# A change to a kernel

A Trainium2 kernel in raw Bass. Each change is traced through the code before it is run; then its result is given, and at the end why.

## The inputs

The reference program's inputs, by name, type and shape:

~~~text
x: float32 [16, 128, 256]
ctx_1024: float32 [16, 128, 256]
mask_BxS2_ff1: float32 [16, 128]
L0_xattn_Wq: float32 [256, 256]
L0_xattn_bq: float32 [256]
L0_xattn_Wk: float32 [256, 256]
L0_xattn_bk: float32 [256]
L0_xattn_Wv: float32 [256, 256]
L0_xattn_bv: float32 [256]
L0_xattn_Wo: float32 [256, 256]
L0_xattn_bo: float32 [256]
L0_ffn_Wr: float32 [256, 8]
L0_ffn_rb: float32 [8]
L0_ffn_W1: float32 [8, 256, 512]
L0_ffn_W2: float32 [8, 512, 256]
L0_ffn_W3: float32 [8, 256, 512]
L0_ffn_Ws1: float32 [256, 512]
L0_ffn_Ws2: float32 [512, 256]
L0_ffn_Ws3: float32 [256, 512]
L1_xattn_Wq: float32 [256, 256]
L1_xattn_bq: float32 [256]
L1_xattn_Wk: float32 [256, 256]
L1_xattn_bk: float32 [256]
L1_xattn_Wv: float32 [256, 256]
L1_xattn_bv: float32 [256]
L1_xattn_Wo: float32 [256, 256]
L1_xattn_bo: float32 [256]
L1_ffn_router_weight: float32 [16, 256]
L1_ffn_e_bias: float32 [16]
L1_ffn_gate_w: float32 [16, 128, 256]
L1_ffn_up_w: float32 [16, 128, 256]
L1_ffn_down_w: float32 [16, 256, 128]
L1_ffn_sh_gate_w: float32 [256, 256]
L1_ffn_sh_up_w: float32 [256, 256]
L1_ffn_sh_down_w: float32 [256, 256]
~~~

## The kernel

This version passes the check below. Parts that the changes do not touch are left out, as marked.

~~~python
from contextlib import ExitStack
import numpy as np
import concourse.bass as bass
from concourse import mybir
B, S, D = 16, 128, 256
HEADS, HD = 16, 16
P = 128
KT = D // P
BLK = 4
NBLK = B // BLK
TOK = B * S
N = BLK * S
# ... lines 13 to 18 stand in the diff
EPS = 1e-5
LOGIT_SCALE = 1.0 / 16.0
ROUTE_SCALE = 2.5
TILE = 256
TILES = (TOK * TOP0 + E0 * (TILE - 1)) // TILE
XW = D + 2
SHARED = UNITS - 2
BIG = 3.3895313892515355e38
def program(nc, x, ctxT, maskrow, tab_in, ident_in, aw, ab, arow, rw, rrow, fw, sort_in, empty_in, sorted_x, summed, out):
# ... lines 28 to 33 left out
    with ctx:
        def sb(stack, name, shape, dt):
            return stack.enter_context(nc.sbuf_tensor(name, shape, dt))
        def sem(name):
            return ctx.enter_context(nc.semaphore(name))
# ... lines 39 to 44 left out
        ident = sb(ctx, "ident", [P, P], F32)
# ... lines 46 to 53 left out
        rope_tab = sb(ctx, "rope_tab", [P, 2, 2, S], F32)
# ... lines 55 to 59 left out
        pick_col = sb(ctx, "pick_col", [P, GRP], F32)
        first_col = sb(ctx, "first_col", [P, 1], F32)
        mask_col = sb(ctx, "mask_col", [P, B], F32)
        mask_b = sb(ctx, "mask_b", [P, B * S], BF16)
        bias_col = [sb(ctx, f"bias_col{l}", [P, 8], F32) for l in range(2)]
        bv_row = [sb(ctx, f"bv_row{l}", [P, D], F32) for l in range(2)]
# ... lines 66 to 70 left out
        EW = E1 + 8
        logit = sb(ctx, "logit", [P, B, E1], F32)
        score = sb(ctx, "score", [P, B, EW], F32)
# ... lines 74 to 79 left out
        at = ExitStack()
        ctx_raw = sb(at, "ctx_raw", [P, KT, N], F32)
        ctx_hi = sb(at, "ctx_hi", [P, KT, N], F32R)
        ctx_lo = sb(at, "ctx_lo", [P, KT, N], F32R)
        aw_hi = sb(at, "aw_hi", [P, 3, KT, D], F32R)
        aw_out = sb(at, "aw_out", [P, KT, D], F32)
        aw_lo = sb(at, "aw_lo", [P, 3, KT, D], F32R)
        aw_pad = sb(at, "aw_pad", [P, KT * D], F32)
        k_full = sb(at, "k_full", [P, 2, KT, N], F32)
# ... lines 89 to 95 stand in the diff
        pick = sb(at, "pick", [P, GRP, P], BF16)
        low_f = sb(at, "low_f", [P, 2, NG, GRP], F32)
        low_rest = sb(at, "low_rest", [P, 2, NG, GRP], F32)
# ... lines 99 to 108 stand in the diff
        aw_raw = sb(at, "aw_raw", [P, 2, KT * D], F32)
        at.close()
        ft = ExitStack()
        w_raw = sb(ft, "w_raw", [P, 4, 1536], F32)
# ... lines 113 to 121 left out
        act_sb = sb(ft, "act_sb", [P, 2, N], F32)
        hid = sb(ft, "hid", [P, 2, N], F32)
        xn_all = sb(ft, "xn_all", [P, B, XW], F32)
        hid_hi = sb(ft, "hid_hi", [P, 2, 2, N], F32R)
        hid_lo = sb(ft, "hid_lo", [P, 2, 2, N], F32R)
# ... lines 127 to 145 left out
        bank = [ctx.enter_context(nc.psum_tensor(f"bank{i}", [P, 512], F32)) for i in range(8)]
# ... lines 147 to 157 left out
        s_wsplit = [sem(f"s_route_split{l}") for l in range(2)]
        def stage_sems(names, l):
            return {n: sem(f"{n}_{l}") for n in names}
# ... lines 161 to 168 stand in the diff
        RT = {n: sem(n) for n in ("rprod", "rT", "rturn", "rcopy", "rfun_in", "rfun")}
        TS = stage_sems(["const_in", "const", "pick", "rank", "idx", "scatter", "tlabel", "w_in0", "w_in1",
                         "w_in2", "w_in3", "w_hi", "w_lo",
# ... lines 172 to 184 left out
        OUT_FROM = [5, 3]
# ... lines 186 to 202 left out
        def slot_bank(l, m, item):
            for pair in PLAN[l].values():
                if (m, item) in pair:
                    return 4 + pair.index((m, item))
# ... lines 207 to 213 stand in the diff
            return it * STEPS + ls
        def tile_no(it, ls, j, J):
            return it * (STEPS * J) + (ls * J + j)
# ... lines 217 to 222 left out
        def router_rows(l, n):
            return xs[0:2 * NE[l], n % 2].rearrange("p c d -> p (c d)")[:, 0:N]
# ... lines 225 to 228 left out
        def _(sp):
# ... lines 230 to 232 left out
            sp.dma_start(ctx_raw[:], ctxT[:, :, 0:N]).then_inc(AT[0]["ctx_in"], 16)
            sp.dma_start(aw_raw[:, 0, :], aw[0][:, W_FROM[0][W_ORDER[0][0]], :]).then_inc(AT[0]["aw_in0"], 16)
            load_x(0)
            sp.dma_start(ident[:], ident_in).then_inc(s_ident, 16)
            sp.dma_start(aw_raw[:, 1, :], aw[0][:, W_FROM[0][W_ORDER[0][1]], :]).then_inc(AT[0]["aw_in1"], 16)
# ... lines 238 to 240 left out
            sp.dma_start(bv_row[0][:], arow[0][0:1, :].to_broadcast([P, D])).then_inc(s_bv, 16)
            load_x(2)
            load_x(3)
            def later_constants():
                sp.dma_start(mask_col[:], maskrow.rearrange("o (b t) -> (o t) b", t=S),
                             allow_slow_non_contiguous=True).then_inc(s_in, 16)
                sp.dma_start(bo_row[0][:], arow[0][1:2, :].to_broadcast([P, D])).then_inc(s_in, 16)
                sp.dma_start(bias_col[1][:], ab[1]).then_inc(s_in, 16)
                sp.dma_start(bv_row[1][:], arow[1][0:1, :].to_broadcast([P, D])).then_inc(s_in, 16)
                sp.dma_start(bo_row[1][:], arow[1][1:2, :].to_broadcast([P, D])).then_inc(s_in, 16)
                for l in range(2):
                    sp.dma_start(route_w[l][:], rw[l]).then_inc(s_in, 16)
                    sp.dma_start(route_b[l][:], rrow[l].to_broadcast([P, NE[l]])).then_inc(s_in, 16)
            for l in range(2):
                a, f, J = AT[l], FF[l], JT[l]
                if l > 0:
                    sp.wait_ge(TS["w_lo"], 2 * TILES - 2)
                    sp.dma_start(ctx_raw[:], ctxT[:, :, 0:N]).then_inc(a["ctx_in"], 16)
                    sp.wait_ge(TS["ycopy"], TILES)
                for i, w in enumerate(W_ORDER[l]):
                    if l == 0 and i < 2:
                        continue
# ... lines 263 to 269 stand in the diff
                    for q in range(2):
                        sp.wait_ge(TS[f"y_out{q}"], 32 * ((TILES + 1 - q) // 2))
                    for n in range(NBLK):
                        src = summed[1 + N * n:1 + N * (n + 1), :].rearrange("(b s) d -> s b d", s=S)
                        sp.dma_start(xn_all[:, BLK * n:BLK * (n + 1), 0:D], src).then_inc(s_x[n], 16)
                if l == 0:
                    later_constants()
                for n in range(l, NBLK - 1):
                    sp.wait_ge(a["ctx_lo"], n + 1)
                    sp.dma_start(ctx_raw[:], ctxT[:, :, n * N + N:n * N + 2 * N]).then_inc(a["ctx_in"], 16)
                if l == 0:
                    sp.dma_start(empty_row[:], empty_in).then_inc(TS["const_in"], 16)
                    sp.wait_ge(TS["const_in"], 16)
                    for c in range(2):
                        dst = sorted_x.rearrange("(t c p) d -> c p t d", c=2, p=P)[c]
                        src = empty_row[:, c, :].unsqueeze(1).to_broadcast([P, TILES, XW])
                        sp.dma_start(dst, src).then_inc(TS["const_in"], 16)
                    dst = summed[1:1 + TOK + TILE, :].rearrange("(p r) d -> p r d", p=P)
                    src = empty_row[:, 0, 0:D].unsqueeze(1).to_broadcast([P, (TOK + TILE) // P, D])
                    sp.dma_start(dst, src).then_inc(TS["const_in"], 16)
# ... lines 290 to 293 left out
                if l == 0:
# ... lines 295 to 311 left out
                    sp.dma_start(mask_f[:], maskrow.to_broadcast([P, TOK])).then_inc(s_mask, 16)
                    with sp.Fori(0, PAIRS - 1) as pair:
                        tile_x(pair + 1, 0)
                        tile_x(pair + 1, 1)
# ... lines 316 to 318 left out
                with sp.Fori(1, HALF) as it:
                    for par in range(2):
                        sp.wait_ge(f["w_lo"], it * 2 + par - 1)
                        src = fw[l][ds(it * 2 + par, 1), :, :].rearrange("u p c -> p (u c)")
                        sp.dma_start(w_raw[:, par, 0:768 * J], src).then_inc(f[f"w_in{par}"], 16)
# ... lines 324 to 329 left out
        def _(pool):
            def add_bias(m, n, bo, a):
                pool.wait_ge(LN["ln_xn"], 4 * (NBLK * m + n) + 4)
                rows = xres[:, BLK * n:BLK * (n + 1), :]
                nc.gpsimd.tensor_tensor(rows, rows, bo[:].unsqueeze(1).to_broadcast([P, BLK, D]),
                                        ALU.add).then_inc(a["xbo"], 1)
# ... lines 336 to 413 left out
            for l in range(2):
# ... lines 415 to 425 left out
                def three_parts(b):
                    pool.wait_ge(a["max"], NG * (b + 1))
                    if b >= 2:
                        pool.wait_ge(a["lowT"], b - 1)
                    parts = low_col[:, b % 2, :].rearrange("p (r c) -> p r c", r=NG)
                    hi, mid, lo = (parts[:, :, GRP * k:GRP * (k + 1)] for k in range(3))
                    full, rest = low_f[:, b % 2], low_rest[:, b % 2]
                    nc.gpsimd.tensor_copy(hi, full).then_inc(a["low3"], 1)
                    pool.wait_ge(a["low3"], 4 * b + 1)
                    nc.gpsimd.tensor_tensor(rest, full, hi, ALU.subtract).then_inc(a["low3"], 1)
                    pool.wait_ge(a["low3"], 4 * b + 2)
                    nc.gpsimd.tensor_copy(mid, rest).then_inc(a["low3"], 1)
                    pool.wait_ge(a["low3"], 4 * b + 3)
# ... lines 439 to 447 stand in the diff
                    pool.wait_ge(a["aw_hi"], 3)
                    nc.gpsimd.tensor_tensor(aw_lo[:, V_W].rearrange("p k d -> p (k d)"), aw_raw[:, 0, :],
                                            aw_hi[:, V_W].rearrange("p k d -> p (k d)").bitcast(F32),
# ... lines 451 to 455 left out
                for b in range(B):
# ... lines 457 to 474 left out
                    if b == 12:
                        pool.wait_ge(a["turn"], 12)
# ... lines 477 to 479 left out
                pool.wait_ge(a["turn"], B)
# ... lines 481 to 489 left out
        def _(act):
# ... lines 491 to 496 left out
            def normal(m, n):
                act.wait_ge(LN["ln_rstd"], 2 * (NBLK * m + n) + 2)
                for t in range(BLK):
                    dst = xn_all[:, BLK * n + t, 0:D] if m % 2 else xn[:, n % 2, t, :]
                    nc.scalar.activation(dst, xres[:, BLK * n + t, :], ACT.Identity, bias=shift[:, n, t:t + 1],
                                         scale=rstd[:, n, t:t + 1]).then_inc(LN["ln_xn"], 1)
            def high(m, n, halves=range(KT)):
                for k in halves:
                    act.wait_ge(LN["ln_T"], 2 * (NBLK * m + n) + k + 1)
                    nc.scalar.activation(xT_hi[:, k, N * n:N * (n + 1)], bank[ln_bank(m, n, k)][:],
                                         ACT.Copy).then_inc(LN["ln_hi"], 1)
            def router_copy(l, n):
# ... lines 509 to 512 left out
                nc.scalar.activation(router_rows(l, n), bank[router_bank(n)][rows, :],
                                     ACT.Copy).then_inc(RT["rT"], 1)
            def tile_weights_high(it, s):
# ... lines 516 to 520 left out
                nc.scalar.activation(w_hi4[s][:], w_raw4[s], ACT.Copy).then_inc(TS["w_hi"], 1)
            def tile_rows_high(it, q):
# ... lines 523 to 525 left out
                nc.scalar.activation(xsT_hi[:, q].rearrange("p k t -> p (k t)"), bank[4][:], ACT.Copy).then_inc(TS["xhi"], 1)
            def tile_out(it, q):
# ... lines 528 to 531 left out
                for c in range(2):
                    w = tile_w[:, j, c:c + 1] if isinstance(it, int) else tile_w[:, ds(j, 1), c]
                    last = nc.scalar.activation(y_sb[:, q, c, :], bank[5 + q][:, D * c:D * (c + 1)], ACT.Copy, scale=w)
                last.then_inc(TS["ycopy"], 1)
            def tile_step(it, s, ahead, more, first):
# ... lines 537 to 543 left out
                nc.scalar.activation(hid_hi[:, s % 2, 0, :], hid[:, s % 2, :],
                                     ACT.Copy).then_inc(TS["hhi"], 1)
# ... lines 546 to 558 left out
            def hidden_high(f, J, it, ls, j, first):
# ... lines 560 to 562 left out
                nc.scalar.activation(hid_hi[:, ls % 2, j, :], hid[:, (ls * J + j) % 2, :],
                                     ACT.Copy).then_inc(f["hhi"], 1)
# ... lines 565 to 572 left out
            for l in range(2):
                a, f, J = AT[l], FF[l], JT[l]
                def weights_high(steps):
                    for i in steps:
                        act.wait_ge(a[f"aw_in{i % 2}"], 16 * (i // 2 + 1))
                        nc.scalar.activation(aw_hi[:, W_ORDER[l][i]].rearrange("p k d -> p (k d)"), aw_raw[:, i % 2, :],
                                             ACT.Copy).then_inc(a["aw_hi"], 1)
                def context_high(m):
# ... lines 581 to 583 left out
                    nc.scalar.activation(ctx_hi[:], ctx_raw[:], ACT.Copy).then_inc(a["ctx_hi"], 1)
                def unit_out(m, item):
                    u = unit_no(l, m, item)
                    if l == 0:
                        if item in (Q0, Q1):
                            act.wait_ge(a["rot"], 2 * m + (u % 2) + 1)
                            for h in range(2):
                                nc.scalar.activation(q_half[:, m % 2, u % 2, h, :], qk[:, u % 2, :], ACT.Copy,
# ... lines 592 to 596 left out
                    src = bank[unit_bank(l, m, item)][:]
                    if item in (K0, K1):
                        nc.scalar.activation(k_full[:, m % 2, u % 2, :], src, ACT.Identity,
                                             bias=bias_col[1][:, u % 2:u % 2 + 1]).then_inc(a["kk"], 1)
                    else:
                        for h in range(2):
                            nc.scalar.activation(q_half[:, m % 2, 1, h, :], src, ACT.Identity, bias=q_bias[:, h:h + 1],
                                                 scale=quarter_col[:, h:h + 1]).then_inc(a["q1set"], 1)
                def raw_out(m, item):
# ... lines 606 to 609 left out
                    nc.scalar.activation(unit_raw[:, u % 2, :], bank[unit_bank(l, m, item)][:],
                                         ACT.Copy).then_inc(a["raw"], 1)
                def low_copy(b):
                    act.wait_ge(a["lowT"], b + 1)
                    nc.scalar.activation(low_row[:, b % 2, :], bank[low_bank(l, b)][:, 0:P], ACT.Copy).then_inc(a["lowcopy"], 1)
                def exponential(b, r):
# ... lines 616 to 628 stand in the diff
                        if b in ((3, 5), (1, 4))[l]:
                            normal(2 * l, 2 + b // 4)
                        if b in (14, 15):
# ... lines 632 to 641 stand in the diff
                        exponential(b, 3)
                        for m, item in items_of(l, b):
                            if l == 1 and item in (K0, K1, Q0, Q1):
                                unit_out(m, item)
# ... lines 646 to 655 left out
                        if l == 0 and b == 0:
                            deviation(0, 2)
                            deviation(0, 3)
                        if b == 12:
# ... lines 660 to 669 stand in the diff
                    root_table()
                    context_high(0)
                    weights_high([0])
                    deviation(0, 0)
# ... lines 674 to 709 left out
                E = NE[l]
                def logits():
                    act.wait_ge(RT["rturn"], NBLK * (l + 1))
                    prods = bank[7][:, 0:B * 2 * E].rearrange("p (b c e) -> p b c e", b=B, c=2)
                    nc.scalar.activation(logit[:, :, 0:E], prods[:, :, 0, :], ACT.Copy,
# ... lines 715 to 743 left out
                if l == 0:
# ... lines 745 to 751 left out
                    left = TILES % 2
# ... lines 753 to 763 left out
        def _(dve):
# ... lines 765 to 770 left out
            def scales(m, n):
                dve.wait_ge(LN["ln_std"], (NBLK * m + n) + 1)
                nc.vector.reciprocal(rstd[:, n, :], std[:, n, :]).then_inc(LN["ln_rstd"], 1)
# ... lines 774 to 776 left out
            def low(m, n, halves=range(KT)):
                for k in halves:
                    dve.wait_ge(LN["ln_hi"], 2 * (NBLK * m + n) + k + 1)
                    cols = slice(N * n, N * (n + 1))
                    nc.vector.tensor_tensor(xT_lo[:, k, cols], bank[ln_bank(m, n, k)][:],
                                            xT_hi[:, k, cols].bitcast(F32), ALU.subtract).then_inc(LN["ln_lo"], 1)
            def route(l, f):
                E, K = NE[l], TOPS[l]
# ... lines 785 to 802 left out
                else:
# ... lines 804 to 808 left out
                    best, pair = r1[0][:], r1[1][:]
# ... lines 810 to 837 left out
                for t in range(B):
                    V.match_replace(taken[:, t, 0:W], top8[:, t, :], score[:, t, 0:W], 3e38).then_inc(f["route"], 1)
# ... lines 840 to 843 left out
                if l == 0:
                    V.memset(pick_bf[:, B, :], 0.0).then_inc(TS["pick"], 1)
                    V.tensor_copy(pick_bf[:, 0:B, :], a0).then_inc(TS["pick"], 1)
                    yield
                    dve.wait_ge(TS["rank"], 1)
                    V.tensor_copy(rank_sb[:], bank[7][:, 256:256 + (B + 1) * E]).then_inc(TS["pick"], 1)
# ... lines 850 to 854 left out
                    dve.wait_ge(TS["pick"], 3)
# ... lines 856 to 880 left out
            def sort_tokens(V, link, picked):
                E = E0
# ... lines 883 to 972 left out
            def picks():
# ... lines 974 to 976 left out
                strips = ident[:].rearrange("p (r c) -> p r c", r=NG)
                nc.vector.tensor_reduce(pick_col[:], strips[:, :, 0:3 * GRP].rearrange("p r (k h) -> p h r k", k=3), AX.XY,
                                        ALU.add).then_inc(s_cols, 1)
                nc.vector.tensor_reduce(first_col[:], strips[:, :, 0], AX.X, ALU.add).then_inc(s_cols, 1)
                dve.wait_ge(s_cols, 3)
                nc.vector.tensor_scalar(quarter_col[:], half_col[:], 0.25, None, ALU.mult).then_inc(s_cols, 1)
                nc.vector.tensor_copy(first_row[:], first_col[:].to_broadcast([P, P])).then_inc(s_cols, 1)
                dve.wait_ge(s_cols, 5)
            def pick_rows():
                nc.vector.tensor_copy(ident_bf[:], ident[:]).then_inc(s_picks, 1)
                nc.vector.tensor_copy(pick[:], pick_col[:].unsqueeze(2).to_broadcast([P, GRP, P])).then_inc(s_picks, 1)
            for l in range(2):
# ... lines 989 to 997 left out
                def unit_build(m, item):
# ... lines 999 to 1003 left out
                    src = bank[unit_bank(l, m, item)]
                    if l == 1:
                        for h in range(2):
                            nc.vector.tensor_scalar(q_half[:, m % 2, 0, h, :], src[:], bias_col[1][:, 2:3],
# ... lines 1008 to 1014 left out
                    flat = src[:]
# ... lines 1016 to 1018 left out
                    for c, dst in enumerate((qk, rope_b)):
                        nc.vector.scalar_tensor_tensor(
                            out=dst[:, r].rearrange("p (b s) -> p b s", b=BLK),
                            in0=flat.rearrange("p (b s) -> p b s", b=BLK),
                            scalar=bias_col[0][:, 2 * q + r:2 * q + r + 1],
                            in1=rope_tab[:, int(q), c].unsqueeze(1).to_broadcast([P, BLK, S]),
# ... lines 1025 to 1027 left out
                def values(m, item):
                    h = (V0, V1).index(item)
                    if m == 0:
                        dve.wait_ge(a["vset"], 2)
# ... lines 1032 to 1040 stand in the diff
                        values(m, item)
                    elif item in (X0, X1):
                        low(2 * l, m, [(X0, X1).index(item)])
                    else:
# ... lines 1045 to 1049 left out
                def lowest(b):
                    if b >= 2:
                        dve.wait_ge(a["low3"], 4 * (b - 1))
                    for r in range(NG):
                        dve.wait_ge(a["score"], b + 1)
                        nc.vector.tensor_reduce(low_f[:, b % 2, r, :],
# ... lines 1056 to 1067 stand in the diff
                    dve.wait_ge(a["wo"], b + 1)
                    nc.vector.tensor_tensor(xres[:, b, :], bank[wo_bank(b)][:, 0:D], xres[:, b, :],
                                            ALU.add).then_inc(a["xadd"], 1)
                def next_statistics(n):
                    dve.wait_ge(a["xadd"], BLK * (n + 1))
                    statistics(2 * l + 1, n)
                def attend():
                    for b in range(B):
# ... lines 1076 to 1082 left out
                            scales(0, 2)
                            scales(0, 3)
                        if b in (10, 11):
                            next_statistics(b - 10)
# ... lines 1087 to 1107 stand in the diff
                    dve.wait_ge(s_x[0], 16)
                    statistics(0, 0)
                    scales(0, 0)
                    picks()
# ... lines 1112 to 1114 left out
                    low(0, 0)
# ... lines 1116 to 1125 left out
                    low(0, 1)
# ... lines 1127 to 1129 left out
                else:
# ... lines 1131 to 1142 left out
                    low(2, 0)
# ... lines 1144 to 1149 left out
                    low(2, 1)
# ... lines 1151 to 1156 left out
                low(2 * l + 1, 1)
                low(2 * l + 1, 2)
# ... lines 1159 to 1182 left out
                if l == 0:
# ... lines 1184 to 1193 left out
                    left = TILES % 2
# ... lines 1195 to 1206 left out
        def _(pe):
            def rows_turned(m, n, k):
                pe.wait_ge(LN["ln_xn"], 4 * (NBLK * m + n) + 4)
                for t in range(BLK):
                    src = xn_all[:, BLK * n + t, 0:D] if m % 2 else xn[:, n % 2, t, :]
                    last = nc.tensor.transpose(bank[ln_bank(m, n, k)][:, P * t:P * (t + 1)],
                                               src[:, P * k:P * (k + 1)], ident[:])
                last.then_inc(LN["ln_T"], 1)
            def products(dst, left, right, finish=True):
# ... lines 1216 to 1218 left out
                for i, (lh, rh) in enumerate(pairs):
                    last = nc.tensor.matmul(dst, lh, rh, start=(i == 0), stop=(i == len(pairs) - 1))
                return last
            def up(l, f, J, it, ls, first, js=None):
# ... lines 1223 to 1225 left out
                for j in js or range(J):
# ... lines 1227 to 1229 left out
                    for c in range(2):
# ... lines 1231 to 1233 left out
                        last = products(bank[2 * r + c][:], (w(w_hi), w(w_lo)),
                                        (lambda k: xT_hi[:, k, cols], lambda k: xT_lo[:, k, cols]))
                    last.then_inc(f["up"], 1)
            def down(f, J, it, ls, first):
# ... lines 1238 to 1241 left out
                for sub in range(BLK):
# ... lines 1243 to 1249 left out
                    dst = bank[4 + 2 * (ls % 2) + sub // 2][:, D * (sub % 2):D * (sub % 2 + 1)]
                    for i, (h, w) in enumerate(pairs):
                        last = nc.tensor.matmul(dst, h, w, start=(i == 0), stop=(i == len(pairs) - 1))
                    if sub % 2:
                        last.then_inc(f["y"], 1)
            def ranks():
                pe.wait_ge(TS["const"], 2)
                pe.wait_ge(TS["pick"], 2)
                dst = bank[7][:, 256:256 + (B + 1) * E0]
                nc.tensor.matmul(dst, before_bf[:], pick_bf[:].rearrange("p b e -> p (b e)"), start=True, stop=False)
                for b in range(B):
                    last = nc.tensor.matmul(dst.rearrange("p (b e) -> p b e", e=E0)[:, b + 1:B + 1, :], ones_bf[:],
                                            pick_bf[:, b, :].unsqueeze(1).to_broadcast([P, B - b, E0]),
                                            start=False, stop=(b == B - 1))
                last.then_inc(TS["rank"], 1)
            def tile_turn(it, q):
# ... lines 1266 to 1269 left out
                for k in range(KT):
                    for c in range(2):
                        last = nc.tensor.transpose(bank[4][:, TILE * k + P * c:TILE * k + P * (c + 1)],
                                                   xs[:, q, c, P * k:P * (k + 1)], ident[:])
                last.then_inc(TS["xT"], 1)
            def tile_up(it, s, first):
# ... lines 1276 to 1281 left out
                for c in range(2):
                    for j in range(2):
                        def w(part):
                            return lambda k: part[s][:, (c * KT + k) * 2 * P + P * j:(c * KT + k) * 2 * P + P * (j + 1)]
                        last = products(bank[2 * (s % 2) + c][:, TILE * j:TILE * (j + 1)], (w(w_hi4), w(w_lo4)),
                                        (lambda k: xsT_hi[:, q, k, :], lambda k: xsT_lo[:, q, k, :]))
                last.then_inc(TS["up"], 1)
            def tile_down(it, s, first):
# ... lines 1290 to 1299 left out
                for i, (c, left, right) in enumerate(todo):
                    last = nc.tensor.matmul(bank[5 + q][:, D * c:D * (c + 1)], left, right,
                                            start=(h == 0 and i == 0), stop=(h == 1 and i == len(todo) - 1))
                last.then_inc(TS["down"], 1)
# ... lines 1304 to 1309 left out
            def router_turn(l, n):
                E = NE[l]
                pe.wait_ge(RT["rT"], NBLK * l + n + 1)
                for t in range(BLK):
                    at_col = 2 * E * (BLK * n + t)
                    last = nc.tensor.transpose(bank[7][:, at_col:at_col + 2 * E],
                                               router_rows(l, n)[:, P * t:P * (t + 1)], ident[0:2 * E, 0:2 * E])
                last.then_inc(RT["rturn"], 1)
# ... lines 1318 to 1328 left out
            for l in range(2):
                a, f, J = AT[l], FF[l], JT[l]
                def unit(m, item):
# ... lines 1332 to 1338 left out
                    else:
                        pe.wait_ge(LN["ln_lo"], 2 * (NBLK * 2 * l + m + 1))
                        cols = slice(N * m, N * (m + 1))
                        right = (lambda k: xT_hi[:, k, cols], lambda k: xT_lo[:, k, cols])
                    products(bank[unit_bank(l, m, item)][:], (wt(aw_hi), wt(aw_lo)), right).then_inc(a["proj"], 1)
                def values(m, item):
                    pe.wait_ge(a["ctx_lo"], m + 1)
                    h = (V0, V1).index(item)
                    for c in range(2):
                        rows = slice(P * (2 * h + c), P * (2 * h + c + 1))
                        last = products(bank[unit_bank(l, m, item)][:, D * c:D * (c + 1)],
                                        (lambda k: ctx_hi[:, k, rows], lambda k: ctx_lo[:, k, rows]),
                                        (lambda k: aw_hi[:, V_W, k, :], lambda k: aw_lo[:, V_W, k, :]))
                    last.then_inc(a["vps"], 1)
# ... lines 1353 to 1359 left out
                def scores(b):
                    n, c = divmod(b, BLK)
                    if c == 0:
                        pe.wait_ge(a["kk"], 2 * n + 2)
                        pe.wait_ge(a["q0set"], 2 * n + 2)
                        pe.wait_ge(a["q1set"], 2 * n + 2)
# ... lines 1366 to 1374 stand in the diff
                            for r in range(NG):
                                rows = slice(32 * r, 32 * r + 32)
                                at_col = 256 * u + S * h
                                last = nc.tensor.matmul(bank[r][:, at_col:at_col + S], q_half[rows, n % 2, u, h, cols],
                                                        k_full[rows, n % 2, u, cols], start=(u == 0 and h == 0),
                                                        stop=(l == 0 and u == KT - 1 and h == 1))
                    if l == 1:
                        for r in range(NG):
                            rows = slice(32 * r, 32 * r + 32)
                            last = nc.tensor.matmul(bank[r][:].rearrange("p (h t) -> p h t", h=GRP), first_row[rows, :],
                                                    mask_b[rows, S * b:S * (b + 1)].unsqueeze(1).to_broadcast([32, GRP, S]),
                                                    start=False, stop=True)
                    last.then_inc(a["score"], 1)
                def scores_turned(b):
                    n, c = divmod(b, BLK)
                    if b >= 1:
                        pe.wait_ge(a["exp"], NG * b)
                    for m, item in items_of(l, b - 1):
                        banks_read(m, item)
                    if b >= 1:
                        pe.wait_ge(a["lowcopy"], b + 1)
                    cols = slice(S * c, S * (c + 1))
                    for u in range(KT):
                        for r in range(NG):
# ... lines 1399 to 1401 left out
                    if b == 0:
                        pe.wait_ge(a["lowcopy"], 1)
                    for h in range(GRP):
                        for r in range(NG):
                            rows = slice(32 * r, 32 * r + 32)
                            last = nc.tensor.matmul(bank[4 + r][:, S * h:S * (h + 1)], pick[rows, h, :],
                                                    low_row[rows, b % 2, :], start=False, stop=(h == GRP - 1))
                    last.then_inc(a["turn"], 1)
# ... lines 1410 to 1422 left out
                def lows_turned(b):
                    if b >= 1:
                        pe.wait_ge(a["exp"], NG * (b - 1) + low_bank(l, b) - 3)
                    pe.wait_ge(a["low3"], 4 * (b + 1))
                    nc.tensor.matmul(bank[low_bank(l, b)][:, 0:P], low_col[:, b % 2, :], ident_bf[:], start=True,
                                     stop=True).then_inc(a["lowT"], 1)
# ... lines 1429 to 1471 stand in the diff
                    last.then_inc(a["wo"], 1)
                def attend():
                    for b in range(B):
# ... lines 1475 to 1478 left out
                            banks_read(1, X0)
                            banks_read(1, X1)
                            scores(1)
# ... lines 1482 to 1505 stand in the diff
                    pe.wait_ge(s_wsplit[l], 2)
                    router_products(0)
                    for k in range(KT):
                        rows_turned(2 * l + 1, 2, k)
                    router_products(1)
                E = NE[l]
                def router_products(n):
# ... lines 1513 to 1515 left out
                    pairs = [(p[:, k, N * n:N * (n + 1)], k) for k in range(KT) for p in (xT_hi, xT_lo)]
                    for i, (p, k) in enumerate(pairs):
                        last = nc.tensor.matmul(bank[router_bank(n)][0:2 * E, :], route_wr[l][:, k].rearrange("p c e -> p (c e)"),
                                                p, start=(i == 0), stop=(i == len(pairs) - 1))
                    last.then_inc(RT["rprod"], 1)
                if l == 0:
# ... lines 1522 to 1537 left out
                    for k in range(KT):
                        pe.wait_ge(a["max"], NG)
# ... lines 1540 to 1544 left out
                else:
# ... lines 1546 to 1567 left out
                    for k in range(KT):
                        pe.wait_ge(a["max"], NG)
# ... lines 1570 to 1575 left out
                pe.wait_ge(a["xadd"], B)
# ... lines 1577 to 1599 left out
                def last_bank_read():
                    if l == 0:
                        pe.wait_ge(TS["pick"], 3)
                    else:
                        pe.wait_ge(RT["rfun_in"], 2)
                if l == 0:
# ... lines 1606 to 1614 left out
                    left = TILES % 2
# ... lines 1616 to 1625 left out
def kernel(**inputs):
# ... lines 1627 to 1684 left out
    sorted_x = nc.dram_tensor("sorted_x", (TILES * TILE, XW), _mybir.dt.float32, kind="Internal").ap()
    summed = nc.dram_tensor("summed", (1 + TOK + TILE, D), _mybir.dt.float32, kind="Internal").ap()
# ... lines 1687 to 1691 left out
~~~

## The check

Each version is built for the chip and then run in the instruction-level simulator with its race detector on. The run must end, and the outputs must be finite and agree with the reference within bounds. A version can fail by a data race, a semaphore race, a deadlock, NaN or inf, wrong values, a read of memory that it has not written, or a refusal by the build. The simulator fills memory that was never written with NaN and refuses most reads of bytes that still belong to an earlier tile. The race detector takes semaphore waits and drains, with what follows from them, as order. Queue order serves between TensorE's matmuls and transposes, except in the row-tile case below; on another engine it does not order a compute instruction's write after an earlier compute instruction's read, whatever the distance. It also counts as data races, when nothing orders them, two engines on one PSUM bank and 32-partition quadrant, reads included; two matmuls from different row tiles of one tiling mode into one bank and quadrant; and two Pool instructions in which different Q7 cores both read or both write the same 16 partitions, the cores being counted from each operand's start partition. A wait on an engine's compute instruction covers its earlier compute instructions. Most reads of SBUF or PSUM bytes last written under another tensor's name are refused, padding included.

## Change 1, to the kernel above

~~~diff
--- before.py
+++ after.py
@@ -13,6 +13,7 @@
 GRP = 4
 NG = HEADS // GRP
 VW = 32
+VG = GRP * VW + HD
 E0, E1 = 8, 16
 TOP0, TOP1 = 2, 4
 UNITS = 18
@@ -89,7 +90,7 @@
         rope_b = sb(at, "rope_b", [P, 2, N], F32)
         qk = sb(at, "qk", [P, 2, N], F32)
         q_half = sb(at, "q_half", [P, 2, KT, 2, N], F32)
-        v_full = sb(at, "v_full", [P, 2, BLK, HEADS, VW], F32)
+        v_full = sb(at, "v_full", [P, 2, BLK, GRP, VG], F32)
         prob = sb(at, "prob", [P, 2, NG, N], F32)
         low_col = sb(at, "low_col", [P, 2, P], BF16)
         low_row = sb(at, "low_row", [P, 2, P], BF16)
@@ -99,10 +100,10 @@
         ident_bf = sb(at, "ident_bf", [P, P], BF16)
         at_pad = sb(at, "at_pad", [P, 384], F32)
         unit_raw = sb(at, "unit_raw", [P, 2, N], F32)
-        at_gap = sb(at, "at_gap", [P, 3112], F32)
-        rden = sb(at, "rden", [P, 2, HEADS], F32)
-        o_turned = sb(at, "o_turned", [P, 2, N], F32)
-        o_sb = sb(at, "o_sb", [P, 2, HEADS, HD], F32)
+        at_gap = sb(at, "at_gap", [P, 3112 - 512 - 64], F32)
+        sum_cols = sb(at, "sum_cols", [P, 2, VW], F32)
+        rden = sb(at, "rden", [P, 2, D], F32)
+        o_pad = sb(at, "o_pad", [P, 1024 + 32], F32)
         oT = sb(at, "oT", [P, 2, KT, P], F32)
         oT_pad = sb(at, "oT_pad", [P, 2 * KT * P], F32)
         xn = sb(at, "xn", [P, 2, BLK, D], F32)
@@ -161,8 +162,7 @@
         LN = {n: sem(n) for n in ("ln_stat", "ln_var", "ln_std", "ln_rstd", "ln_xn", "ln_T", "ln_hi", "ln_lo")}
         AT = [stage_sems(["aw_in0", "aw_in1", "aw_in2", "aw_hi", "aw_lo", "aw_lov", "ctx_in", "ctx_hi", "ctx_lo",
                           "proj", "raw", "rope", "rot", "q0set", "q1set", "kk", "vps", "vset", "v",
-                          "score", "max", "low3", "lowT", "lowset", "lowcopy", "turn", "exp", "pv", "ocopy", "oback", "rden", "o",
-                          "oT", "ocopied", "wo", "xadd", "xbo"], l)
+                          "score", "max", "low3", "lowT", "lowset", "lowcopy", "turn", "exp", "pv", "rden", "o", "sums", "wo", "xadd", "xbo"], l)
               for l in range(2)]
         FF = [stage_sems(["w_in0", "w_in1", "w_hi", "w_lo", "up", "act", "hid", "hhi", "hlo", "y", "acc",
                           "route"], l) for l in range(2)]
@@ -207,7 +207,7 @@
         def low_bank(l, b):
             return (4, 5, 7)[len(items_of(l, b - 1))] if b else 1
         def wo_bank(b):
-            return 3 if b == B - 2 else 2
+            return 2 if b == B - 1 else 1
         HALF = UNITS // 2
         STEPS = 2 * NBLK
         def step_no(it, ls):
@@ -263,7 +263,11 @@
                     if i >= 2:
                         sp.wait_ge(a["aw_lo"], 1)
                     sp.dma_start(aw_raw[:, i % 2, :], aw[l][:, W_FROM[l][w], :]).then_inc(a[f"aw_in{i % 2}"], 16)
-                sp.dma_start(aw_out[:].rearrange("p k d -> p (k d)"), aw[l][:, OUT_FROM[l], :]).then_inc(a["aw_in2"], 16)
+                for q in range(GRP):
+                    for h in range(2):
+                        at_row, from_row = VW * q + HD * h, HD * (GRP * h + q)
+                        sp.dma_start(aw_out[at_row:at_row + HD].rearrange("p k d -> p (k d)"),
+                                     aw[l][from_row:from_row + HD, OUT_FROM[l], :]).then_inc(a["aw_in2"], 16)
                 if l == 1:
                     sp.wait_ge(a["ctx_lo"], 1)
                     sp.dma_start(ctx_raw[:], ctxT[:, :, N:2 * N]).then_inc(a["ctx_in"], 16)
@@ -439,9 +443,10 @@
                     nc.gpsimd.tensor_tensor(lo, rest, mid, ALU.subtract).then_inc(a["low3"], 1)
                 nc.gpsimd.memset(v_full[:], 0.0).then_inc(a["vset"], 1)
                 nc.gpsimd.memset(low_col[:], 0.0).then_inc(a["lowset"], 1)
-                pool.wait_ge(a["vset"], 1)
-                nc.gpsimd.memset(v_full[:, :, :, :, HD], 1.0).then_inc(a["vset"], 1)
+                nc.gpsimd.memset(sum_cols[:], 0.0).then_inc(a["vset"], 1)
                 pool.wait_ge(a["vset"], 2)
+                for h in range(2):
+                    nc.gpsimd.memset(sum_cols[:, h, HD * h:HD * (h + 1)], 1.0).then_inc(a["sums"], 1)
                 pool.wait_ge(a["lowset"], 1)
                 if l == 0:
                     rotate(0, K0)
@@ -616,13 +621,6 @@
                     act.wait_ge(a["turn"], b + 1)
                     nc.scalar.activation(prob[:, b % 2, r, :], bank[4 + r][:], ACT.Exp,
                                          bias=mask_col[:, b:b + 1] if l else zero_col[:]).then_inc(a["exp"], 1)
-                def output_copy(b):
-                    act.wait_ge(a["pv"], b + 1)
-                    nc.scalar.activation(o_turned[:, b % 2, :], bank[0][:], ACT.Copy).then_inc(a["ocopy"], 1)
-                def output_turned_copy(b):
-                    act.wait_ge(a["oT"], b + 1)
-                    nc.scalar.activation(oT[:, b % 2].rearrange("p k t -> p (k t)"), bank[1][:, 0:KT * P],
-                                         ACT.Copy).then_inc(a["ocopied"], 1)
                 def attend():
                     low_copy(0)
                     for b in range(B):
@@ -632,10 +630,6 @@
                             normal(2 * l + 1, b - 14)
                         exponential(b, 0)
                         exponential(b, 1)
-                        if b >= 1:
-                            output_copy(b - 1)
-                        if b >= 2:
-                            output_turned_copy(b - 2)
                         if l == 0 and (b // BLK + 1, Q0) in items_of(l, b - 1):
                             unit_out(b // BLK + 1, Q0)
                         exponential(b, 2)
@@ -660,10 +654,7 @@
                             deviation(2 * l + 1, 0)
                             deviation(2 * l + 1, 1)
                     deviation(2 * l + 1, 2)
-                    output_copy(B - 1)
-                    output_turned_copy(B - 2)
                     high(2 * l + 1, 0)
-                    output_turned_copy(B - 1)
                     normal(2 * l + 1, 2)
                     high(2 * l + 1, 1)
                 if l == 0:
@@ -1032,9 +1023,10 @@
                     dve.wait_ge(a["vps"], 2 * m + h + 1)
                     src = bank[unit_bank(l, m, item)]
                     for c in range(2):
-                        nc.vector.tensor_tensor(v_full[:, m % 2, 2 * h + c, :, 0:HD],
-                                                src[:, D * c:D * (c + 1)].rearrange("p (h d) -> p h d", h=HEADS),
-                                                bv_row[l][:].rearrange("p (h d) -> p h d", h=HEADS),
+                        dst = v_full[:, m % 2, 2 * h + c, :, 0:GRP * VW].rearrange("p g (q w) -> p g q w", w=VW)
+                        nc.vector.tensor_tensor(dst[:, :, :, 0:HD],
+                                                src[:, D * c:D * (c + 1)].rearrange("p (g q d) -> p g q d", g=GRP, d=HD),
+                                                bv_row[l][:].rearrange("p (g q d) -> p g q d", g=GRP, d=HD),
                                                 ALU.add).then_inc(a["v"], 1)
                 def made_item(m, item):
                     if item in (V0, V1):
@@ -1056,12 +1048,10 @@
                                                 bank[r][:].rearrange("p (h t) -> p h t", h=GRP), AX.X, ALU.max,
                                                 negate=True).then_inc(a["max"], 1)
                 def output(b):
-                    dve.wait_ge(a["oback"], b + 1)
-                    back = bank[0][:].rearrange("p (h w) -> p h w", w=VW)
-                    nc.vector.reciprocal(rden[:, b % 2, :], back[:, :, HD]).then_inc(a["rden"], 1)
+                    dve.wait_ge(a["pv"], b + 1)
+                    nc.vector.reciprocal(rden[:, b % 2, :], bank[0][:, D:2 * D]).then_inc(a["rden"], 1)
                     dve.wait_ge(a["rden"], b + 1)
-                    nc.vector.tensor_tensor(o_sb[:, b % 2], back[:, :, 0:HD],
-                                            rden[:, b % 2].unsqueeze(2).to_broadcast([P, HEADS, HD]),
+                    nc.vector.tensor_tensor(oT[:, b % 2].rearrange("p k t -> p (k t)"), bank[0][:, 0:D], rden[:, b % 2, :],
                                             ALU.mult).then_inc(a["o"], 1)
                 def residual(b):
                     dve.wait_ge(a["xbo"], b // BLK + 1)
@@ -1087,21 +1077,20 @@
                         if b == 13:
                             scales(2 * l + 1, 0)
                             scales(2 * l + 1, 1)
-                        if b >= 3:
-                            residual(b - 3)
                         if b >= 1:
                             output(b - 1)
+                        if b >= 2:
+                            residual(b - 2)
                         if b == 14:
                             next_statistics(2)
                         for m, item in items_of(l, b):
                             if l == 1 or item != Q1:
                                 made_item(m, item)
                     scales(2 * l + 1, 2)
-                    residual(B - 3)
                     output(B - 1)
-                    low(2 * l + 1, 0)
                     residual(B - 2)
                     residual(B - 1)
+                    low(2 * l + 1, 0)
                 if l == 0:
                     context_low()
                     weights_low([0])
@@ -1366,9 +1355,7 @@
                     if b >= 3:
                         pe.wait_ge(a["o"], b - 2)
                     if b >= 4:
-                        pe.wait_ge(a["ocopied"], b - 3)
-                    if b >= 5:
-                        pe.wait_ge(a["xadd"], b - 4)
+                        pe.wait_ge(a["xadd"], b - 3)
                     cols = slice(S * c, S * (c + 1))
                     for u in range(KT):
                         for h in range(2):
@@ -1429,43 +1416,35 @@
                 def weighed(b):
                     n, c = divmod(b, BLK)
                     pe.wait_ge(a["exp"], NG * (b + 1))
+                    if b == 0:
+                        pe.wait_ge(a["sums"], 2)
                     if c == 0:
                         pe.wait_ge(a["v"], BLK * (n + 1))
                     if b >= 1:
                         pe.wait_ge(a["o"], b)
                     if b + 2 < B:
                         pe.wait_ge(a["max"], NG * (b + 2) + 1)
-                    for pair in range(2):
+                    strips = v_full[:, n % 2, c].rearrange("p g w -> p (g w)")
+                    for sums in range(2):
                         for u in range(KT):
-                            for q in range(4):
-                                r, j = 2 * pair + q // 2, q % 2
-                                last = nc.tensor.matmul(bank[0][32 * q:32 * q + VW, S * (2 * u + pair):S * (2 * u + pair + 1)],
-                                                        v_full[:, n % 2, c, 8 * u + 2 * r + j, :],
-                                                        prob[:, b % 2, r, S * (2 * u + j):S * (2 * u + j + 1)],
-                                                        start=True, stop=True)
+                            for h in range(2):
+                                for q in range(GRP):
+                                    r, j = 2 * h + q // 2, q % 2
+                                    at_strip = 2 * VG * u + GRP * VW * h + VW * q
+                                    left = sum_cols[:, h, :] if sums else strips[:, at_strip:at_strip + VW]
+                                    at_col = D * sums + S * u
+                                    last = nc.tensor.matmul(bank[0][VW * q:VW * (q + 1), at_col:at_col + S], left,
+                                                            prob[:, b % 2, r, S * (2 * u + j):S * (2 * u + j + 1)],
+                                                            start=(sums == 0 and u == 0 and h == 0),
+                                                            stop=(sums == 1 and u == KT - 1 and h == 1))
                     last.then_inc(a["pv"], 1)
-                def turned_back(b):
-                    pe.wait_ge(a["ocopy"], b + 1)
-                    for g in range(NG):
-                        last = nc.tensor.transpose(bank[0][:, S * g:S * (g + 1)], o_turned[:, b % 2, S * g:S * (g + 1)],
-                                                   ident[:])
-                    last.then_inc(a["oback"], 1)
-                def output_turned(b):
+                def projected(b):
                     pe.wait_ge(a["o"], b + 1)
                     pe.wait_ge(a["max"], NG * (b + 3) + 2 if b + 3 < B else NG * B)
-                    if b >= 1:
-                        pe.wait_ge(a["ocopied"], b)
-                    for k in range(KT):
-                        src = o_sb[:, b % 2, 8 * k:8 * (k + 1), :].rearrange("p h d -> p (h d)")
-                        last = nc.tensor.transpose(bank[1][:, P * k:P * (k + 1)], src, ident[:])
-                    last.then_inc(a["oT"], 1)
-                def projected(b):
-                    pe.wait_ge(a["ocopied"], b + 1)
-                    pe.wait_ge(a["max"], NG * (b + 4) + 3 if b + 4 < B else NG * B)
-                    if b >= 1 and b != B - 2:
+                    if 1 <= b < B - 1:
                         pe.wait_ge(a["xadd"], b)
                     if b == 0:
-                        pe.wait_ge(a["aw_in2"], 16)
+                        pe.wait_ge(a["aw_in2"], 16 * 2 * GRP)
                     for k in range(KT):
                         last = nc.tensor.matmul(bank[wo_bank(b)][:, 0:D], oT[:, b % 2, k, :], aw_out[:, k, :],
                                                 start=(k == 0), stop=(k == KT - 1))
@@ -1482,24 +1461,16 @@
                         if b >= 1:
                             weighed(b - 1)
                         if b >= 2:
-                            output_turned(b - 2)
-                        if b >= 3:
-                            projected(b - 3)
-                        if b >= 1:
-                            turned_back(b - 1)
+                            projected(b - 2)
                         for i, item in enumerate(items_of(l, b)):
                             pe.wait_ge(a["exp"], NG * b + i + 1)
                             make_item(*item)
                         if b + 1 < B:
                             lows_turned(b + 1)
                     weighed(B - 1)
-                    output_turned(B - 2)
-                    projected(B - 3)
-                    turned_back(B - 1)
+                    projected(B - 2)
                     for k in range(KT):
                         rows_turned(2 * l + 1, 0, k)
-                    output_turned(B - 1)
-                    projected(B - 2)
                     projected(B - 1)
                     for k in range(KT):
                         rows_turned(2 * l + 1, 1, k)
~~~

### Trace

1. Hunks in order.
 - `VG = GRP * VW + HD` = 144.
 - `v_full` becomes [P,2,4,4,144].
 - `at_gap` shrinks by 576 words. `sum_cols` is new, `rden` becomes [P,2,256], `o_turned` and `o_sb` become `o_pad`.
 - Semaphores `ocopy`, `oback`, `oT`, `ocopied`, `lowset`-side users go or stay as listed; `sums` is new.
 - `wo_bank` becomes bank 1, or bank 2 for the last b.
 - `aw_out` comes in by eight DMAs, rows permuted.
 - Pool: `sum_cols` zeroed, then two blocks of ones.
 - ACT: both output copies removed.
 - DVE: `values`, `output`, `residual` order, `low(2l+1,0)` later.
 - PE: `scores` waits, `weighed`, `projected`, both turns removed.

2. Strips. Flat offset is 288u + 128h + 32q. For u=0, h=0, q=1 it is 32: head 1 in 32..47, zeros in 48..63. For h=1, q=0 it is 128: pad 128..143, then head 4 at 144..159. For u=1, h=1, q=3 it is 512..543: group 3 starts at 432, so offset 80..111 is the zeros of q=2, then head 15. The `prob` index r=2h+q//2, j=q%2 names head 8u+4h+q, the same head. Output rows are 32q+16h+d. The DMA puts row 16(4h+q) at 32q+16h. These agree.

3. PSUM bits in bank 0. Does `start` on (sums 0, u 0, h 0) suffice? It is issued once for each q, thus once per quadrant. The Trainium skill's PSUM page says the clear covers bank × written quadrants, and a later write overwrites where the bit is clear and adds where set. For each q, columns 0..127 are written then added to; 128..255, 256..383 and 384..511 are each overwritten by h=0 and added to by h=1. The sums leave every row of a denominator nonzero: h=0 fills rows 0..15 of the quadrant, h=1 rows 16..31. Settled as right.

4. `sum_cols`: zero `memset` brings `vset` to 2, `pool.wait_ge(a["vset"], 2)` precedes the ones, and PE has `pe.wait_ge(a["sums"], 2)`. The pad of `v_full` is zeroed by the whole-tensor memset before `values`, which waits `vset` 2. Each write has its ordering against the accesses to the same tensor by its own name.

5. Bank 0 and 1 waits. At PE trip b=6, `scores(7)` waits `o` 5 and `xadd` 4, so outputs 0..4 and residuals 0..3 are over. `weighed(5)` waits `o` 5 and `max` 29, which is batch 7, r=0. `projected(4)` waits `o` 5, `max` 30 (bank 1 of batch 7 read) and `xadd` 4. The next `scores(8)` waits `xadd` 5, residual 4. At the end, `projected(14)` waits `max` 64 and `xadd` 14, and `projected(15)` takes bank 2, read out by `max` 64. No circular wait appears: DVE trip b runs `output(b-1)` then `residual(b-2)`, whose matmul follows `weighed(b-1)` on PE. `next_statistics(2)` needs `xadd` 12; trip 14 has reached 13.

6. `oT[b%2]` is overwritten by `output(b)`, which waits `pv` b+1. `weighed(b)` is issued after `projected(b-2)`, so that wait covers the older read. `rden[b%2]`: the previous read is covered through `o`, PE's wait on `o`, and `pv`. `aw_out`: 8 × 16 = 128 matches `16 * 2 * GRP`. The multiply reads one PSUM tensor and one SBUF tensor, which is legal.

7. Layout, in 4-byte words from the base of `at`. `ctx_raw`..`k_full` end at 9216; `rope_b` 10240, `qk` 11264, `q_half` 15360. Before, `v_full` ended at 19456, `prob` 23552, `low_col` 23680, `low_row` 23808, `pick` 24064, `low_f` 24096, `low_rest` 24128, `ident_bf` 24192, `at_pad` 24576, `unit_raw` 25600, `at_gap` 28712. After, `v_full` ends at 19968 and the next ones slide by 512: `low_f` 24576..24608, `low_rest` 24608..24640, `ident_bf` 24640..24704, `at_pad` to 25088, `unit_raw` 25088..26112, `at_gap` 26112..28648, `sum_cols` to 28712. The tail stays: `rden`+`o_pad` = 512+1056 = 1568 = 32+1024+512.

8. Does any `ft` tensor live during attention? `at.close()` precedes `ft`, so both start at one base. ACT's `normal` writes `xn_all` for odd m, and `attend` calls `normal(2 * l + 1, b - 14)` at b = 14 and 15. So `xn_all`, 16 × 258 = 4128 words, is written while attention runs.

9. Where is `xn_all`? Lines 113 to 121 are left out, so its start is not printed. It lies after `w_raw` (6144), `act_sb` and `hid`, thus at 8192 or later. In the passing layout its blocks must miss live `prob`, `low_*`, `ident_bf`, `oT`. Up to the end of `oT_pad`, the one idle stretch that holds 4128 words is `unit_raw` plus `at_gap`, 24576..28712, 4136 words. A start at 24584 ends at 28712 exactly, where the gap ends. Sizes of names seen in use support it: 6144 × 3 for raw, high and low weights, 1032 for `xs` (two tiles, two halves of 258), 1024 each for `xsT_hi`, `xsT_lo`, `y_sb`, `act_sb`, `hid` give 18432+1032+5120 = 24584. This is an inference from sizes; a start beyond the attention stack remains possible.

10. Consequence at l=0. Block 0 of `xn_all` is 24584..24840. It now covers the end of `low_f`, all of `low_rest` and all of `ident_bf`, which formerly ended at 24192. ACT at b=14 runs `normal(1, 0)` before `exponential(14, 0)`. PE's `lows_turned(15)` then waits `exp` of at least 57, so after that write, and reads `ident_bf[:]`, whose bytes now carry normalized rows written as `xn_all`. That is ordered and certain under this placement: a read of another tensor's data.

11. Is there a race beside it? DVE's `lowest(15)` writes `low_f[:, 1]`, 24592..24608, when `scores(15)` is ready. ACT's `normal(1, 0)` waits only `ln_rstd`, raised by `scales(1, 0)` in DVE trip 13; the printed lines show no wait between the two writes. So a write-write race is possible at about the same moment, and Pool's `low_rest` write for b=15 meets the same bytes. The unordered pair is a data race to the detector whatever the timing, and the write comes before the `ident_bf` read in time. The refused read, however, needs no unseen wait.

12. Weighing. Arithmetic, bits, semaphores and banks close. The 512-word slide of `low_f`, `low_rest` and `ident_bf` onto the bytes that `xn_all` appears to own is the fault, resting on an inferred start. The forecast is a refused read of `ident_bf` or `low_f` bytes under another name, near b=14 of the first layer, with a data race on the same bytes as the close alternative.

Verdict before the run: it reads memory that it has not written, or goes out of bounds (chance of passing: 27 in 100).

### Result

The version failed with a data race.

~~~text
RaceCondition: Single-core race (core 0)
WRITE(low_f) without proper synchronization with prior op WRITE(xn_all) which is Activation instruction #138, but this WRITE is only synchronized with Activation instructions through #133.
Prior Instruction I-1464 : ACT Activation wait:S[ln_rstd]>=10 out=[dt.float32@xn_all_set:[[4128, 128], [1, 256]]] in=[dt.float32@xres_set:[[4096, 128], [1, 256]], dt.float32@shift_set:[[16, 128], [1, 1]], dt.float32@rstd_set:[[16, 128], [1, 1]], 0] func=ActivationFunctionType.Identity  update:S[ln_xn]++1
Current Instruction I-2770 : DVE TensorReduce wait:S[score_0]>=16 out=[dt.float32@low_f_set+16:[[32, 128], [1, 4]]] in=[dt.float32@bank0_set:[[512, 128], [128, 4], [1, 128]]] op=AluOpType.max axis=AxisListType.X negate=True  update:S[max_0]++1
~~~

## Trying a fix

Step 11 found this: `xn_all` is I-1464, covered only through 133 of 138, `low_f` is I-2770. The 512 words added to `v_full` can be absorbed below `unit_raw`: 384 from `at_pad`, 128 by moving `low_row`. `sum_cols`, put inside `at_gap`, is the same slip.

~~~diff
--- before.py
+++ after.py
@@ -94,15 +94,14 @@
         prob = sb(at, "prob", [P, 2, NG, N], F32)
         low_col = sb(at, "low_col", [P, 2, P], BF16)
-        low_row = sb(at, "low_row", [P, 2, P], BF16)
         pick = sb(at, "pick", [P, GRP, P], BF16)
         low_f = sb(at, "low_f", [P, 2, NG, GRP], F32)
         low_rest = sb(at, "low_rest", [P, 2, NG, GRP], F32)
         ident_bf = sb(at, "ident_bf", [P, P], BF16)
-        at_pad = sb(at, "at_pad", [P, 384], F32)
         unit_raw = sb(at, "unit_raw", [P, 2, N], F32)
-        at_gap = sb(at, "at_gap", [P, 3112 - 512 - 64], F32)
+        at_gap = sb(at, "at_gap", [P, 3112], F32)
         sum_cols = sb(at, "sum_cols", [P, 2, VW], F32)
         rden = sb(at, "rden", [P, 2, D], F32)
-        o_pad = sb(at, "o_pad", [P, 1024 + 32], F32)
+        low_row = sb(at, "low_row", [P, 2, P], BF16)
+        o_pad = sb(at, "o_pad", [P, 1024 + 32 - 64 - 128], F32)
         oT = sb(at, "oT", [P, 2, KT, P], F32)
         oT_pad = sb(at, "oT_pad", [P, 2 * KT * P], F32)
~~~

`ident_bf` ends at 24576, so `unit_raw` and the full 3112-word gap regain their places. The tail is 64 + 512 + 128 + 864 = 1568 words, so `oT` stays put. `sum_cols` and `low_row` now lie under what is likely `hid_hi`; Pool's unprinted waits before its second-layer memsets likely cover the last tile. The remaining risks are those waits, a hidden use of `at_pad`, and a fault elsewhere in the change. Chance of passing: 72 in 100.

The patched version passed the check.

The pass confirms that `low_f`, `low_rest` and `ident_bf` at their new offsets clear the detector; the patched version was not run on a chip. It cures the fault, keeps the whole change and gives up only padding. Moving `low_f`, `low_rest` and `ident_bf`, also 128 words, would fit as well. That `sum_cols` is "the same slip" rests on the inferred start of `xn_all`; no run tested its move alone. `hid_hi` and Pool's waits are guesses at left-out lines.

## Why change 1 failed

The deciding rule is placement by order of allocation: `at.close()` precedes `ft`, so both stacks hand out the same bytes, and each tensor behind the grown one slides, up to the padding that shrinks by as much (here `at_gap`). Two engines that use such bytes under two names, at least one of them writing, need an order between them, by waits or drains. In the earlier passing kernel `ident_bf` ended at 24192, clear of `xn_all`; that distance, not a wait, protected these lines.

A chip would be harmed (not run): `exp` ≥ 57 puts `lows_turned(15)` after all of `normal(1, 0)`, whose rows lie over `ident_bf`.

The trace in hindsight. Step 11 held the answer: "the printed lines show no wait between the two writes". The last sentence of step 11 is true as far as it goes: the refused read of `ident_bf` "needs no unseen wait". The error is to take that as a reason to put this read first, as the forecast of step 12 and the verdict do.

Step 11 says itself that "the write comes before the `ident_bf` read in time", but it shows no chain for this, and the forecast does not use it. `lows_turned(15)` waits `pe.wait_ge(a["low3"], 4 * (b + 1))`, that is 64. `three_parts(15)` raises the last of those only after `pool.wait_ge(a["max"], NG * (b + 1))`, again 64. `max` reaches 64 only after all of `lowest(15)`. So the `low_f` write comes before the `ident_bf` read on every schedule, and the race is met first.

The layout sums of step 7 and the start of 24584 in step 9 agree with the message, which does not itself fix the exact start. Step 9 leaves out `at_pad`, the padding in front of `unit_raw`: the idle stretch was 24192..28712, 4520 words, so only the sum of sizes points to 24584. Step 1 is loose about `lowset`, which stays. The overlap of `low_rest` and `ident_bf` with `xn_all` is removed by the same moves in the patched version.

To carry over. When a tensor grows in a stack whose bytes a later stack reuses, recompute the offsets of everything after it and compare them with what the other stack writes early. Then rank the faults found by following the semaphore chain between them.
